# A change to a kernel

A Trainium2 kernel in Tile for eight cores. Each change is traced through the code before it is run; then its result is given, and at the end why.

## The inputs

From the reference program:

~~~python
kernel_name = 'mk_early_fusion_d1_tok_img512_r4_6033d2'
~~~

The reference program's inputs, by name, type and shape, before any split over the cores:

~~~text
x: bfloat16 [64, 3, 224, 224]
txt: bfloat16 [64, 128, 128]
L0_tok_W: bfloat16 [128, 2352]
L0_tok_b: bfloat16 [128]
L0_tok_class_token: bfloat16 [1, 128]
L0_tok_pos_embed: bfloat16 [65, 128]
L0_attn_W_qkv: bfloat16 [128, 256]
L0_attn_gn_qkv_scale: bfloat16 [256]
L0_attn_gn_qkv_bias: bfloat16 [256]
L0_attn_rel_emb: bfloat16 [32, 511]
L0_attn_gn_out_scale: bfloat16 [128]
L0_attn_gn_out_bias: bfloat16 [128]
L0_ffn_Wg: bfloat16 [128, 8]
L0_ffn_W1: bfloat16 [8, 128, 512]
L0_ffn_b1: bfloat16 [8, 512]
L0_ffn_W2: bfloat16 [8, 512, 128]
L0_ffn_b2: bfloat16 [8, 128]
~~~

## The kernel

This version passes the check below.

~~~python
from contextlib import nullcontext
import numpy as np
import ml_dtypes
from concourse import mybir, bass
AF = mybir.ActivationFunctionType
ALU = mybir.AluOpType
AX = mybir.AxisListType
F32 = mybir.dt.float32
I32 = mybir.dt.int32
BF = mybir.dt.bfloat16
L = 193
NT = 25
LI = 200
TK = 97
def input_shard_spec():
    A = ("core_a", "core_b", "hbm")
    return {"x": (A, None, None, None), "txt": (A, None, None)}
def _consts():
    p = np.arange(128)[:, None]
    n = np.arange(128)[None, :]
    ident = (p == n).astype(np.float32)
    cmat = ident - 1.0 / 128
    onesm = np.full((128, 128), 1.0 / 128, np.float32)
    maskq = (np.arange(16)[None, :] == p // 8).astype(np.float32)
    maskz = (((p % 32) // 16) == (np.arange(32)[None, :] % 2)).astype(np.float32)
    fold = np.zeros((128, 4, 2, 32), np.float32)
    r = np.arange(128)
    for hh in range(2):
        fold[r, r // 32, hh, hh * 16 + r % 16] = 1.0
    msub = ident.copy()
    msub[0, :] = -1.0
    msub[:, 0] = 0.0
    cb = np.concatenate([ident, cmat, onesm, maskq, maskz, fold.reshape(128, 256), msub], axis=1)
    g8 = (p // 8 == n // 8) / 8.0
    g4 = (p // 4 == n // 4) / 4.0
    h = (n % 64) // 8
    d = n % 8
    selq = (p == h * 16 + 8 + d).astype(np.float32)
    selk = (p == h * 16 + d).astype(np.float32)
    selb = [(p // 8 == b * 8 + n // 16).astype(np.float32) for b in range(2)]
    masks = (np.arange(8)[None, :] == p % 8).astype(np.float32)
    cf = np.concatenate([g8, g4, selq, selk], axis=1).astype(np.float32)
    cb = np.concatenate([cb] + selb + [masks], axis=1)
    return cb.astype(ml_dtypes.bfloat16), cf
def kernel(tc, ins, outs):
    nc = tc.nc
    out = outs[0]
    V, S, G, T = nc.vector, nc.scalar, nc.gpsimd, nc.tensor
    cb_np, cf_np = _consts()
    cb_d = nc.inline_tensor(cb_np, name="cbf16")
    cf_d = nc.inline_tensor(cf_np, name="cf32")
    with tc.sbuf_pool(name="cst", bufs=1) as cst, \
         tc.sbuf_pool(name="wk", bufs=1) as wk, \
         tc.tile_pool(name="dr", bufs=1, space=bass.MemoryType.DRAM) as dr, \
         tc.psum_pool(name="pa", bufs=3) as pa:
        def atile(shape, dt=F32):
            return pa.tile(shape, dt, name="a", tag="a")
        pq_cm = tc.psum_pool(name="pq", bufs=2)
        pt_cm = tc.psum_pool(name="pt", bufs=3)
        pq, ptp = pq_cm.__enter__(), pt_cm.__enter__()
        mainp = {}
        def ptile(shape, dt=F32):
            return pq.tile(shape, dt, name="q", tag="q")
        def ttile(shape, dt=F32):
            return ptp.tile(shape, dt, name="t", tag="t")
        def htile(shape, dt=F32):
            return mainp["h"].tile(shape, dt, name="h", tag="h")
        ET_ = mybir.EngineType
        man = tc.manual_schedule(engines={ET_.Activation, ET_.SP})
        man.__enter__()
        man_pe = tc.manual_schedule(engines={ET_.PE})
        man_pe.__enter__()
        su = wk
        t0_cm = tc.sbuf_pool(name="t0", bufs=1)
        t0 = t0_cm.__enter__()
        Wn = t0.tile([128, 2352], BF, name="Wn")
        xt = [t0.tile([84, 2, 8, 224], BF, name="xt", tag="xt", bufs=2) for p in range(2)]
        txt = su.tile([128, 8, 128], BF, name="txt")
        cb = cst.tile([128, cb_np.shape[1]], BF, name="cb")
        cf = cst.tile([128, 512], F32, name="cf")
        wn = cst.tile([128, 8, 32], BF, name="wn")
        pos = cst.tile([65, 128], BF, name="pos")
        pr = cst.tile([16, 128], BF, name="pr")
        RX = cst.tile([128, 217], BF, name="RX")
        RVa = t0.tile([128, 16, LI], BF, name="RVa")
        RVb = t0.tile([65, 16, LI], BF, name="RVb")
        RV0 = cst.tile([128, 4, NT, 32], BF, name="RV0")
        RV1 = cst.tile([65, 4, NT, 32], BF, name="RV1")
        W1 = t0.tile([128, 8, 512], BF, name="W1")
        W2 = cst.tile([128, 32, 128], BF, name="W2")
        W1r = t0.tile([128, 8, 512], BF, name="W1r")
        wg = cst.tile([128, 8], BF, name="wg")
        rel = ins["L0_attn_rel_emb"]
        nc.sync.dma_start(out=Wn[:], in_=ins["L0_tok_W"][:, :])
        def load_x(p, engs):
            if p >= 2:
                xt.append(t0.tile([84, 2, 8, 224], BF, name="xt", tag="xt", bufs=2))
            for b in range(2):
                for c in range(3):
                    engs[b].dma_start(out=xt[p][28 * c:28 * c + 28, b],
                                      in_=ins["x"][2 * p + b, c].rearrange("(y i) w -> i y w", i=28))
        S.dma_start(out=cb[:], in_=cb_d[:, :])
        load_x(0, (nc.sync, S))
        S.dma_start(out=pos[:], in_=ins["L0_tok_pos_embed"][:, :])
        S.dma_start(out=txt[:], in_=ins["txt"][:].rearrange("b t c -> t b c"))
        nc.sync.dma_start(out=wn[:], in_=ins["L0_attn_W_qkv"][:].rearrange("c (h t) -> c h t", h=8))
        nc.sync.dma_start(out=cf[:], in_=cf_d[:, :])
        G.dma_start(out=pr[0:1, :], in_=ins["L0_tok_class_token"][:, :])
        G.dma_start(out=pr[1:2, :], in_=ins["L0_tok_b"][:].unsqueeze(0))
        for r, nm in ((2, "L0_attn_gn_qkv_scale"), (4, "L0_attn_gn_qkv_bias")):
            v = ins[nm][:].rearrange("(o h t) -> o h t", o=1, h=8)
            dst = pr[r:r + 1, :].rearrange("o (h t) -> o h t", h=8)
            G.dma_start(out=dst[:, :, 0:8], in_=v[:, :, 8:16])
            G.dma_start(out=dst[:, :, 8:16], in_=v[:, :, 0:8])
            G.dma_start(out=pr[r + 1:r + 2, :].rearrange("o (h t) -> o h t", h=8), in_=v[:, :, 16:32])
        G.dma_start(out=pr[6:7, :], in_=ins["L0_attn_gn_out_scale"][:].unsqueeze(0))
        G.dma_start(out=pr[7:8, :], in_=ins["L0_attn_gn_out_bias"][:].unsqueeze(0))
        G.dma_start(out=pr[8:16, :], in_=ins["L0_ffn_b2"][:, :])
        G.dma_start(out=wg[:], in_=ins["L0_ffn_Wg"][:, :])
        for s in range(8):
            nc.sync.dma_start(out=RX[16 * s:16 * s + 16, :],
                        in_=bass.AP(tensor=rel, offset=25 * s, ap=[[511, 16], [1, 217]]))
        load_x(1, (nc.sync, nc.sync))
        def loads_rv():
            nc.sync.dma_start(out=RVa[:], in_=bass.AP(tensor=rel, offset=16 * 511, ap=[[1, 128], [511, 16], [1, LI]]))
            nc.sync.dma_start(out=RVb[:], in_=bass.AP(tensor=rel, offset=16 * 511 + 128, ap=[[1, 65], [511, 16], [1, LI]]))
        def loads_w1():
            nc.sync.dma_start(out=W1[:], in_=ins["L0_ffn_W1"][:].rearrange("e d f -> d e f"))
        def loads_w1r():
            nc.sync.dma_start(out=W1r[:], in_=bass.AP(tensor=ins["L0_ffn_W1"], offset=0, ap=[[0, 128], [128 * 512, 8], [1, 512]]))
        def loads_w2():
            nc.sync.dma_start(out=W2[:], in_=ins["L0_ffn_W2"][:].rearrange("e (k f) d -> f (e k) d", f=128))
        o = 0
        ident = cb[:, o:o + 128]; o += 128
        cmat = cb[:, o:o + 128]; o += 128
        onesm = cb[:, o:o + 128]; o += 128
        maskq = cb[:, o:o + 16]; o += 16
        maskz = cb[:, o:o + 32]; o += 32
        fold = cb[:, o:o + 256].rearrange("p (q k m) -> p q k m", q=4, k=2); o += 256
        msub = cb[:, o:o + 128]; o += 128
        g8, g4, selq, selk = (cf[:, 128 * k:128 * k + 128] for k in range(4))
        selb = [cb[:, o:o + 128], cb[:, o + 128:o + 256]]
        masks = cb[:, o + 256:o + 264]
        nhalf = cst.tile([128, 4], F32, name="nhalf")
        G.memset(nhalf[:], -0.5)
        ebase = cst.tile([128, 4], F32, name="ebase")
        G.memset(ebase[:], float(np.e))
        onec = cst.tile([128, 1], BF, name="onec")
        G.memset(onec[:], 1.0)
        S.preload_act_table_set("natural_log_exp_and_others")
        eps5 = cst.tile([128, 1], F32, name="eps5")
        eps4 = cst.tile([128, 1], F32, name="eps4")
        G.memset(eps5[:], 1e-5)
        G.memset(eps4[:], 1e-4)
        hT = [cst.tile([128, 2, 194], BF, name=f"hT{p}") for p in range(4)]
        XL = [cst.tile([128, 2, L], BF, name=f"XL{p}") for p in range(4)]
        LREL = [cst.tile([128, 16, LI], BF, name=f"LREL{k}") for k in range(2)]
        LQK = [cst.tile([128, 16, LI], BF, name=f"LQK{p}") for p in range(2)]
        maskqf = cst.tile([128, 16, L], BF, name="maskqf")
        QQ = [cst.tile([128, L], BF, name=f"QQ{p}") for p in range(4)]
        KR = [cst.tile([128, L], BF, name=f"KR{p}") for p in range(4)]
        VP0 = [cst.tile([128, 2, 8, 32], BF, name=f"VP0{p}") for p in range(4)]
        VP1 = [cst.tile([65, 2, 8, 32], BF, name=f"VP1{p}") for p in range(4)]
        for p in range(4):
            G.memset(VP0[p][:], 0.0)
            G.memset(VP1[p][:], 0.0)
        for p in range(4):
            G.memset(hT[p][:, :, L:194], 0.0)
        for k in range(2):
            G.memset(LQK[k][:, :, L:LI], 0.0)
        wA = cst.tile([128, 8, 16], BF, name="wA")
        wV = cst.tile([128, 8, 16], BF, name="wV")
        wQ = cst.tile([128, 8, 8], BF, name="wQ")
        wK = cst.tile([128, 8, 8], BF, name="wK")
        G.tensor_copy(wA[:, :, 0:8], wn[:, :, 8:16])
        G.tensor_copy(wA[:, :, 8:16], wn[:, :, 0:8])
        G.tensor_copy(wV[:], wn[:, :, 16:32])
        G.tensor_copy(wQ[:], wn[:, :, 0:8])
        G.tensor_copy(wK[:], wn[:, :, 8:16])
        scr = [dr.tile([2, 128, L], BF, name=f"scr{p}") for p in range(4)]
        wts = [cst.tile([128, 2, 4 * TK], BF, name=f"wt_{p}") for p in range(3)]
        hot0 = wts[2][:].rearrange("p i t -> p (i t)")[:, 0:512]
        V.memset(hot0, 0.0)
        for k in range(2):
            V.memset(LREL[k][:].rearrange("p a b -> p (a b)").bitcast(F32), 0.0)
        def warm(n):
            w = ttile([128, 512])
            for _ in range(n):
                T.matmul(w[:], lhsT=hot0[:, 0:128], rhs=hot0, start=True, stop=True)
        warm(10)
        WT = su.tile([84, 28, 128], BF, name="WT")
        Wv = Wn[:].rearrange("h (q j) -> h q j", j=28)
        def wt_part(k):
            wp = ttile([128, 1024], BF)
            for j in range(7):
                T.transpose(wp[0:84, 128 * j:128 * j + 128], Wv[:, :, 7 * k + j], ident)
            eng = V.tensor_copy if k % 2 == 0 else S.copy
            eng(WT[:, 7 * k:7 * k + 7, :], wp[0:84, 0:896].rearrange("p (j h) -> p j h", j=7))
        PT = cst.tile([128, 16], F32, name="PT")
        posT = cst.tile([128, 65], F32, name="posT")
        wgc = cst.tile([128, 8], BF, name="wgc")
        gos, gob = PT[:, 6:7], PT[:, 7:8]
        b2c = cst.tile([128, 1], F32, name="b2c")
        def params():
            ps = atile([128, 1024], BF)
            T.transpose(ps[:, 0:16], pr[:], ident[0:16, 0:16])
            T.transpose(ps[:, 16:81], pos[:], ident[0:65, 0:65])
            V.tensor_copy(PT[:], ps[:, 0:16])
            V.tensor_copy(posT[:], ps[:, 16:81])
        def params2():
            V.tensor_reduce(out=b2c[:], in_=PT[:, 8:16], axis=AX.X, op=ALU.add)
            V.tensor_scalar(out=b2c[:], in0=b2c[:], scalar1=2.0, scalar2=None, op0=ALU.mult)
            ps = atile([128, 64])
            T.matmul(ps[:, 0:8], lhsT=cmat, rhs=wg[:], start=True, stop=True)
            V.tensor_copy(wgc[:], ps[:, 0:8])
        def rsqrt(v, np_, n):
            G.tensor_tensor(out=v, in0=v, in1=nhalf[0:np_, 0:n], op=ALU.pow)
        def prep_a(p):
            h = hT[p]
            tile_ = ttile
            def words():
                tp = (tile_ if p else atile)([128, 1024], BF)
                for b in range(2):
                    T.transpose(tp[:, 128 * b:128 * b + 128], txt[:, 2 * p + b, :], ident)
                S.copy(h[:, :, 65:L], tp[:, 0:256].rearrange("p (b t) -> p b t", b=2))
            if p:
                words()
            pt = tile_([128, 2, 64])
            xv = xt[p][:].rearrange("q b y (w j) -> q (b y) w j", j=28)
            for j in range(28):
                T.matmul(pt[:].rearrange("h b (y w) -> h (b y) w", w=8), lhsT=WT[:, j, :], rhs=xv[:, :, :, j],
                         start=(j == 0), stop=(j == 27))
                if j % (14 if p == 1 else 7) == (13 if p == 1 else 6):
                    yield
            if p == 0:
                params()
                words()
            V.scalar_tensor_tensor(out=h[:, :, 1:65], in0=pt[:], scalar=PT[:, 1:2],
                                   in1=posT[:, 1:65].unsqueeze(1).to_broadcast([128, 2, 64]),
                                   op0=ALU.add, op1=ALU.mult)
            V.tensor_tensor(out=h[:, :, 0:1], in0=PT[:, 0:1].unsqueeze(1).to_broadcast([128, 2, 1]),
                            in1=posT[:, 0:1].unsqueeze(1).to_broadcast([128, 2, 1]), op=ALU.mult)
            yield
            hc = tile_([128, 2, L])
            T.matmul(hc[:], lhsT=cmat, rhs=h[:, :, 0:L], start=True, stop=True)
            sq = su.tile([128, 2, L], BF, name="sq", tag="sq", bufs=1)
            S.activation(sq[:], hc[:], AF.Square)
            yield
            va = tile_([128, 2, L])
            T.matmul(va[:], lhsT=onesm, rhs=sq[:], start=True, stop=True)
            rs = su.tile([128, 2, L], F32, name="rs", tag="rs", bufs=1)
            S.activation(rs[:], va[:], AF.Ln, bias=eps5[:])
            S.activation(rs[:], rs[:], AF.Exp, scale=-0.5)
            xl = XL[p]
            V.tensor_tensor(out=xl[:], in0=hc[:], in1=rs[:], op=ALU.mult)
            yield
        acs = {}
        def prep_b(p):
            xl = XL[p]
            def proj(w, rev):
                t = ptile([128, 2, L])
                T.matmul(t[:], lhsT=w[:].rearrange("c h e -> c (h e)"), rhs=xl[:, :, ::-1] if rev else xl[:], start=True, stop=True)
                return t
            st = wk.tile([128, 4, 6], F32, name="st", tag="st", bufs=2)
            mv = wk.tile([128, 4, 3], F32, name="mv", tag="mv", bufs=2)
            for c, w in ((0, wA), (1, wV)):
                t = proj(w, c)
                for b in range(2):
                    V.bn_stats(out=st[:, 2 * c + b], in_=t[:, b])
            for k in range(4):
                V.bn_aggr(out=mv[:, k, 0:2], in_=st[:, k])
            V.tensor_tensor(out=mv[:, :, 2], in0=mv[:, :, 0], in1=mv[:, :, 0], op=ALU.mult)
            yield
            gp = ptile([128, 64])
            T.matmul(gp[:, 0:12], lhsT=g8, rhs=mv[:].rearrange("p a b -> p (a b)"), start=True, stop=True)
            gs = wk.tile([128, 4, 3], F32, name="gs", tag="gs", bufs=2)
            V.tensor_copy(gs[:].rearrange("p a b -> p (a b)"), gp[:, 0:12])
            vg = wk.tile([128, 4], F32, name="vg", tag="vg", bufs=2)
            m2 = wk.tile([128, 4], F32, name="m2", tag="m2", bufs=2)
            V.tensor_tensor(out=m2[:], in0=gs[:, :, 0], in1=gs[:, :, 0], op=ALU.mult)
            V.tensor_tensor(out=vg[:], in0=gs[:, :, 1], in1=gs[:, :, 2], op=ALU.add)
            V.scalar_tensor_tensor(out=vg[:], in0=vg[:], scalar=1e-4, in1=m2[:], op0=ALU.add, op1=ALU.subtract)
            if True:
                S.activation(vg[:], vg[:], AF.Ln)
                S.activation(vg[:], vg[:], AF.Exp, scale=-0.5)
            else:
                rsqrt(vg[:], 128, 4)
            ac = acs[p] = wk.tile([128, 4, 2], F32, name=f"ac{p}")
            V.tensor_tensor(out=ac[:, :, 0].rearrange("p (k b) -> p k b", k=2), in0=vg[:].rearrange("p (k b) -> p k b", k=2),
                            in1=PT[:, 2:4].unsqueeze(2).to_broadcast([128, 2, 2]), op=ALU.mult)
            V.tensor_tensor(out=m2[:], in0=gs[:, :, 0], in1=ac[:, :, 0], op=ALU.mult)
            V.tensor_tensor(out=ac[:, :, 1].rearrange("p (k b) -> p k b", k=2),
                            in0=PT[:, 4:6].unsqueeze(2).to_broadcast([128, 2, 2]),
                            in1=m2[:].rearrange("p (k b) -> p k b", k=2), op=ALU.subtract)
            yield
            t = proj(wA, 0)
            qn = su.tile([128, 2, L], BF, name="qn", tag="qn", bufs=2)
            for b in range(2):
                if p >= 2:
                    S.activation(qn[:, b], t[:, b], AF.Identity, bias=ac[:, b, 1:2], scale=ac[:, b, 0:1])
                else:
                    V.tensor_scalar(out=qn[:, b], in0=t[:, b], scalar1=ac[:, b, 0:1], scalar2=ac[:, b, 1:2],
                                    op0=ALU.mult, op1=ALU.add)
            nc.sync.dma_start(out=scr[p][:].rearrange("b c t -> c b t"), in_=qn[:])
            if p < 2:
                fill_rel(p)
            gq = ptile([128, 64])
            T.matmul(gq[:, 0:4], lhsT=selq, rhs=ac[:, 0:2].rearrange("p a b -> p (a b)"), start=True, stop=True)
            T.matmul(gq[:, 4:8], lhsT=selk, rhs=ac[:, 0:2].rearrange("p a b -> p (a b)"), start=True, stop=True)
            aq = wk.tile([128, 2, 2], F32, name="aq", tag="aq", bufs=2)
            gqv = gq[:, 0:8].rearrange("p (q b c) -> p q b c", q=2, b=2)
            V.tensor_copy(aq[0:64], gqv[0:64, :, 0])
            V.tensor_copy(aq[64:128], gqv[64:128, :, 1])
            yield
            qk = ptile([128, 2, L])
            for c, w in ((0, wQ), (1, wK)):
                for b in range(2):
                    T.matmul(qk[64 * b:64 * b + 64, c], lhsT=w[:].rearrange("c h e -> c (h e)"),
                             rhs=xl[:, b, ::-1] if c else xl[:, b, :], start=True, stop=True)
            if True:
                S.activation(QQ[p][:], qk[:, 0], AF.Identity, bias=aq[:, 0, 1:2], scale=aq[:, 0, 0:1])
            else:
                V.tensor_scalar(out=QQ[p][:], in0=qk[:, 0], scalar1=aq[:, 0, 0:1], scalar2=aq[:, 0, 1:2], op0=ALU.mult, op1=ALU.add)
            V.tensor_scalar(out=KR[p][:], in0=qk[:, 1], scalar1=aq[:, 1, 0:1], scalar2=aq[:, 1, 1:2], op0=ALU.mult, op1=ALU.add)
            if p < 2:
                fill_qk(p)
            yield
        def prep_v(p):
            tile_ = atile if p else ptile
            ac = acs[p]
            t = tile_([128, 2, L])
            T.matmul(t[:], lhsT=wV[:].rearrange("c h e -> c (h e)"), rhs=XL[p][:, :, ::-1], start=True, stop=True)
            vn = su.tile([128, 2, L], BF, name="vn", tag="vn", bufs=2)
            for b in range(2):
                if p == 0:
                    S.activation(vn[:, b], t[:, b], AF.Identity, bias=ac[:, 2 + b, 1:2], scale=ac[:, 2 + b, 0:1])
                else:
                    V.tensor_scalar(out=vn[:, b], in0=t[:, b], scalar1=ac[:, 2 + b, 0:1], scalar2=ac[:, 2 + b, 1:2], op0=ALU.mult, op1=ALU.add)
            yield
            if p:
                yield 'gap'
                yield 'gap'
            vp = tile_([128, 4, 128], BF)
            for b in range(2):
                T.transpose(vp[:, b], vn[:, b, 0:128], ident)
                T.transpose(vp[0:65, 2 + b], vn[:, b, 128:L], ident)
            for b in range(2):
                for (dst, src) in ((VP0[p], vp[:, b]), (VP1[p], vp[0:65, 2 + b])):
                    for hh in range(2):
                        V.tensor_copy(dst[:, b].rearrange("p (g k) m -> p g k m", k=2)[:, :, hh, 16 * hh:16 * hh + 16],
                                      src.rearrange("p (g k d) -> p g k d", k=2, d=16)[:, :, hh])
            yield
        def fill_rel(p):
            for s in range(8):
                ni = min(25, L - 25 * s)
                nc.sync.dma_start(out=LREL[p % 2][16 * s:16 * s + 16, :, 25 * s:25 * s + ni],
                                  in_=scr[p][:, :, 25 * s:25 * s + ni].rearrange("b (h e) t -> e (b h) t", e=16))
        def fill_qk(p):
            (V if p < 1 else G).tensor_tensor(out=LQK[p % 2][:, :, 0:L], in0=QQ[p][:].unsqueeze(1).to_broadcast([128, 16, L]),
                                              in1=maskqf[:], op=ALU.mult)
        G.tensor_copy(maskqf[:], maskq.unsqueeze(2).to_broadcast([128, 16, L]))
        def relayout():
            for dst, src in ((RV0, RVa), (RV1, RVb)):
                for q in range(4):
                    for k in range(2):
                        G.tensor_copy(dst[:, q, :, 16 * k:16 * k + 16],
                                      src[:, :, 50 * q + 25 * k:50 * q + 25 * k + 25].rearrange("j d a -> j a d"))
                    yield
        Es, Ts = {}, {}
        def t_alloc(p):
            ET0 = wk.tile([128, NT, 128], BF, name="ET0", tag="ET0")
            ET1 = wk.tile([65, NT, 128], BF, name="ET1", tag="ET1")
            Z = wk.tile([128, NT, 32], BF, name="Z", tag="Z")
            Ts[p] = (ET0, ET1, Z)
        def chain_tile(p):
            return ttile if p == 0 else atile
        def flip(p, q):
            ET0, ET1, Z = Ts[p]
            E = Es[p]
            n = min(4, NT - 4 * q)
            ep = chain_tile(p)([128, 8, 128], BF)
            for k in range(n):
                T.transpose(ep[:, k], E[:, 4 * q + k, 0:128], ident)
                T.transpose(ep[0:65, 4 + k], E[:, 4 * q + k, 128:L], ident)
            V.tensor_copy(ET0[:, 4 * q:4 * q + n], ep[:, 0:n])
            (S.copy if p == 0 else V.tensor_copy)(ET1[:, 4 * q:4 * q + n], ep[0:65, 4:4 + n])
        def wve(p, q):
            ET0, ET1, Z = Ts[p]
            n = min(4, NT - 4 * q)
            wp = chain_tile(p)([128, 4, 32])
            for a in range(4 * q, 4 * q + n):
                for rv, et in ((RV0, ET0), (RV1, ET1)):
                    mv_ = et[:, a].rearrange("p (n s) -> p n s", s=8)
                    for g in range(4):
                        T.matmul(wp[32 * g:32 * g + 32, a - 4 * q].rearrange("p (n k) -> p n k", k=2), lhsT=rv[:, g, a],
                                 rhs=mv_[:, :, 2 * g:2 * g + 2], start=(et is ET0), stop=True,
                                 skip_group_check=True, tile_position=(0, 32 * g))
            V.tensor_tensor(out=Z[:, 4 * q:4 * q + n], in0=wp[:, 0:n],
                            in1=maskz.unsqueeze(1).to_broadcast([128, n, 32]), op=ALU.mult)
        def attn_t(p):
            t_alloc(p)
            for q in range(9):
                if q < 7:
                    flip(p, q)
                if q >= 2:
                    wve(p, q - 2)
                yield 'heavy'
        def first(p):
            lrel = LREL[p % 2][:].rearrange("p n i -> p (n i)").rearrange("p (n a) -> p n a", a=NT)
            lqk = LQK[p % 2][:].rearrange("p n i -> p (n i)").rearrange("p (n a) -> p n a", a=NT)
            E = Es[p] = wk.tile([128, NT, L], BF, name="E", tag="E", bufs=3)
            for g in range(13):
                n = min(2, NT - 2 * g)
                ps = atile([128, 2, L])
                for k in range(n):
                    a = 2 * g + k
                    T.matmul(ps[:, k], lhsT=lrel[:, :, a], rhs=RX[:, a:a + L], start=True, stop=False)
                    T.matmul(ps[:, k], lhsT=lqk[:, :, a], rhs=KR[p][:], start=False, stop=True)
                nm = wk.tile([128, 2], F32, name="nm", tag="nm", bufs=4)
                V.tensor_reduce(out=nm[:, 0:n], in_=ps[:, 0:n], axis=AX.X, op=ALU.max, negate=True)
                for k in range(n):
                    S.activation(E[:, 2 * g + k], ps[:, k], AF.Exp, bias=nm[:, k:k + 1])
                yield
        def attn_out(p, h2, wt):
            gaps = (5, 6, 2) if p else (2, 5, 2)
            tile_ = chain_tile(p)
            ET0, ET1, Z = Ts[p]
            RB = wk.tile([128, 2, LI], F32, name="RB", tag="RB")
            sm = tile_([128, 2, 256])
            for a in range(NT):
                T.matmul(sm[:, 0, a:a + 1], lhsT=ET0[:, a], rhs=onec[:], start=True, stop=False)
                T.matmul(sm[:, 0, a:a + 1], lhsT=ET1[:, a], rhs=onec[0:65], start=False, stop=True)
            rr = wk.tile([128, NT], F32, name="rr", tag="rr", bufs=2)
            V.reciprocal(out=rr[:], in_=sm[:, 0, 0:NT])
            rm = wk.tile([128, 8, NT], BF, name="rm", tag="rm", bufs=1)
            (V if p == 0 else G).tensor_tensor(out=rm[:], in0=rr[:].unsqueeze(1).to_broadcast([128, 8, NT]),
                            in1=masks.unsqueeze(2).to_broadcast([128, 8, NT]), op=ALU.mult)
            yield
            rb = tile_([128, 2, 256])
            for b in range(2):
                T.matmul(rb[:, b, 0:LI], lhsT=selb[b], rhs=rm[:].rearrange("p s a -> p (s a)"), start=True, stop=True)
            V.tensor_copy(RB[:], rb[:, :, 0:LI])
            yield 'av'
            st = wk.tile([128, 2, 6], F32, name="st2", tag="st2", bufs=2)
            mv = wk.tile([128, 2, 3], F32, name="mv2", tag="mv2", bufs=2)
            O = wk.tile([128, 2, LI], F32, name="O", tag="O", bufs=1)
            for b in range(2):
                av = tile_([128, 256])
                avv = av[:, 0:LI].rearrange("p (s a) -> p a s", a=NT)
                for kc in range(2):
                    for hh in range(2):
                        for g in range(4):
                            h = 2 * g + hh
                            lhsT, src = (VP0[p][:, b, h], ET0) if kc == 0 else (VP1[p][:, b, h], ET1)
                            T.matmul(avv[32 * g:32 * g + 32], lhsT=lhsT, rhs=src[:, :, 8 * (b * 8 + h):8 * (b * 8 + h) + 8],
                                     start=(kc == 0 and hh == 0), stop=True,
                                     skip_group_check=True, tile_position=(0, 32 * g))
                for hh in range(2):
                    for q in range(4):
                        for g in range(4):
                            bh = b * 8 + 2 * g + hh
                            T.matmul(avv[32 * g:32 * g + 32, :, 2 * q:2 * q + 2], lhsT=fold[:, q, hh],
                                     rhs=Z[:, :, 2 * bh:2 * bh + 2], start=False, stop=True,
                                     skip_group_check=True, tile_position=(0, 32 * g))
                V.tensor_tensor(out=O[:, b], in0=av[:, 0:LI], in1=RB[:, b], op=ALU.mult)
                V.bn_stats(out=st[:, b], in_=O[:, b, 0:L])
                V.bn_aggr(out=mv[:, b, 0:2], in_=st[:, b])
                yield
            V.tensor_tensor(out=mv[:, :, 2], in0=mv[:, :, 0], in1=mv[:, :, 0], op=ALU.mult)
            yield 'gap'
            gp = tile_([128, 64])
            T.matmul(gp[:, 0:6], lhsT=g4, rhs=mv[:].rearrange("p a b -> p (a b)"), start=True, stop=True)
            gs = wk.tile([128, 2, 3], F32, name="gs2", tag="gs2", bufs=2)
            V.tensor_copy(gs[:].rearrange("p a b -> p (a b)"), gp[:, 0:6])
            vg = wk.tile([128, 2], F32, name="vg2", tag="vg2", bufs=2)
            m2 = wk.tile([128, 2], F32, name="m22", tag="m22", bufs=2)
            V.tensor_tensor(out=m2[:], in0=gs[:, :, 0], in1=gs[:, :, 0], op=ALU.mult)
            V.tensor_tensor(out=vg[:], in0=gs[:, :, 1], in1=gs[:, :, 2], op=ALU.add)
            V.scalar_tensor_tensor(out=vg[:], in0=vg[:], scalar=1e-4, in1=m2[:], op0=ALU.add, op1=ALU.subtract)
            if p == 0:
                S.activation(vg[:], vg[:], AF.Ln)
                S.activation(vg[:], vg[:], AF.Exp, scale=-0.5)
            else:
                rsqrt(vg[:], 128, 2)
            av_ = wk.tile([128, 2], F32, name="ga", tag="ga", bufs=2)
            cv_ = wk.tile([128, 2], F32, name="gc", tag="gc", bufs=2)
            V.tensor_scalar(out=av_[:], in0=vg[:], scalar1=gos, scalar2=None, op0=ALU.mult)
            V.tensor_tensor(out=m2[:], in0=gs[:, :, 0], in1=av_[:], op=ALU.mult)
            V.tensor_scalar(out=cv_[:], in0=m2[:], scalar1=-1.0, scalar2=gob, op0=ALU.mult, op1=ALU.add)
            yield
            tmp = wk.tile([128, 2, L], F32, name="tmp", tag="tmp", bufs=1)
            for b in range(2):
                V.tensor_scalar(out=tmp[:, b], in0=O[:, b, 0:L], scalar1=av_[:, b:b + 1], scalar2=cv_[:, b:b + 1], op0=ALU.mult, op1=ALU.add)
            V.tensor_tensor(out=h2[:, :, 0:L], in0=tmp[:], in1=hT[p][:, :, 0:L], op=ALU.add)
            V.memset(h2[:, :, L:194], 0.0)
            for _ in range(gaps[0]):
                yield 'gap'
            yield 'ln2'
            tp = tile_([128, 4, 128], BF)
            lg = tile_([128, 64])
            for b in range(2):
                for k in range(2):
                    T.transpose(tp[0:TK, 2 * b + k], h2[:, b, k::2], ident)
                    T.matmul(lg[0:TK, 8 * (2 * b + k):8 * (2 * b + k) + 8], lhsT=h2[:, b, k::2], rhs=wgc[:], start=True, stop=True)
            st4 = wk.tile([128, 4, 6], F32, name="st4", tag="st4", bufs=2)
            mv4 = wk.tile([128, 4, 2], F32, name="mv4", tag="mv4", bufs=2)
            t8 = wk.tile([128, 4, 8], F32, name="t8", tag="t8", bufs=2)
            tps = wk.tile([128, 4, 128], BF, name="tps", tag="tps", bufs=1)
            V.tensor_copy(tps[0:TK], tp[0:TK])
            for k in range(4):
                V.bn_stats(out=st4[0:TK, k], in_=tps[0:TK, k])
            for k in range(4):
                V.bn_aggr(out=mv4[0:TK, k], in_=st4[0:TK, k])
            for k in range(4):
                V.max(out=t8[0:TK, k], in_=lg[0:TK, 8 * k:8 * k + 8])
            vv = wk.tile([128, 4], F32, name="vv", tag="vv", bufs=2)
            V.tensor_scalar(out=vv[0:TK], in0=mv4[0:TK, :, 1], scalar1=1e-5, scalar2=None, op0=ALU.add)
            dl = wk.tile([128, 4], F32, name="dl", tag="dl", bufs=2)
            V.tensor_tensor(out=dl[0:TK], in0=t8[0:TK, :, 1], in1=t8[0:TK, :, 0], op=ALU.subtract)
            rp = wk.tile([128, 2, 4], F32, name="rp", tag="rp", bufs=2)
            if p == 0:
                S.activation(vv[0:TK], vv[0:TK], AF.Ln)
                S.activation(vv[0:TK], vv[0:TK], AF.Exp, scale=-0.5)
                V.tensor_tensor(out=dl[0:TK], in0=dl[0:TK], in1=vv[0:TK, 0:4], op=ALU.mult)
                S.activation(dl[0:TK], dl[0:TK], AF.Exp)
                for _ in range(gaps[1]):
                    yield 'gap'
                th = wk.tile([128, 4], F32, name="th", tag="th", bufs=2)
                V.tensor_scalar(out=th[0:TK], in0=dl[0:TK], scalar1=1.0, scalar2=None, op0=ALU.add)
                V.reciprocal(out=th[0:TK], in_=th[0:TK])
                V.tensor_tensor(out=rp[0:TK, 0], in0=th[0:TK], in1=vv[0:TK, 0:4], op=ALU.mult)
                V.tensor_tensor(out=rp[0:TK, 1], in0=rp[0:TK, 0], in1=dl[0:TK], op=ALU.mult)
            else:
                rsqrt(vv[0:TK], TK, 4)
                V.tensor_tensor(out=dl[0:TK], in0=dl[0:TK], in1=vv[0:TK, 0:4], op=ALU.mult)
                hv = wk.tile([128, 2, 4], F32, name="hv", tag="hv", bufs=2)
                for i in range(2):
                    V.tensor_scalar(out=hv[0:TK, i], in0=vv[0:TK], scalar1=i - 0.5, scalar2=None, op0=ALU.mult)
                for _ in range(gaps[1] - 1):
                    yield 'gap'
                S.activation(dl[0:TK], dl[0:TK], AF.Tanh, scale=0.5)
                yield 'gap'
                for i in range(2):
                    V.scalar_tensor_tensor(out=rp[0:TK, i], in0=dl[0:TK], scalar=2.0 * i - 1.0, in1=hv[0:TK, i],
                                           op0=ALU.add, op1=ALU.mult)
            wi = wk.tile([128, 2, 4, 128], BF, name="wi", tag="wi", bufs=1)
            V.memset(wi[0:TK, :, :, 0:1], 1.0)
            for i in range(2):
                for k in range(4):
                    (G if p == 0 and k % 2 else V).tensor_scalar(out=wi[0:TK, i, k, 1:128], in0=tps[0:TK, k, 1:128], scalar1=mv4[0:TK, k, 0:1],
                                    scalar2=rp[0:TK, i, k:k + 1], op0=ALU.subtract, op1=ALU.mult)
            for _ in range(gaps[2]):
                yield 'gap'
            wtp = tile_([128, 8, TK + 1], BF)
            for i in range(2):
                for k in range(4):
                    T.transpose(wtp[:, 4 * i + k, 0:TK], wi[0:TK, i, k], ident[0:TK, 0:TK])
            V.tensor_copy(wt[:].rearrange("p i (k t) -> p (i k) t", k=4), wtp[:, :, 0:TK])
            yield
        W1p = cst.tile([128, 8, 512], BF, name="W1p")
        def prep_ffn():
            for e in range(8):
                G.tensor_tensor(out=W1p[:, e], in0=W1[:, e], in1=W1r[:, e], op=ALU.subtract)
                yield
            G.dma_start(out=W1p[0:1], in_=ins["L0_ffn_b1"][:].unsqueeze(0))
        NC4 = 4 * TK
        def ffn(p, wt, h2, snd):
            acc = mainp["o"].tile([128, NC4], F32, name="acc", tag="o")
            pend = []
            def mm2(after=None):
                ft, src = pend.pop(0)
                with tc.issue_after(after) if after is not None else nullcontext():
                    T.matmul(acc[:], lhsT=W2[:, ft], rhs=src, start=(ft == 0), stop=(ft == 31 and not pend))
            for ft in range(32):
                hp = htile([128, 2, 512])
                for i in range(2):
                    mm1 = T.matmul(hp[:, i, 0:NC4], lhsT=W1p[:, ft // 4, 128 * (ft % 4):128 * (ft % 4) + 128], rhs=wt[:, i], start=True, stop=True)
                if len(pend) > 4:
                    mm2(mm1.ins)
                hb = ff.tile([128, 2, NC4], BF, name="hb", tag="hb", bufs=6)
                S.activation(hb[:], hp[:, :, 0:NC4], AF.Gelu)
                if p == 3 and ft == 31:
                    pend += [(ft, hb[:, 0]), (ft, hb[:, 1])]
                    yield
                    break
                hs = ff.tile([128, NC4], BF, name="hs", tag="hs", bufs=7)
                (V if ft % 2 == 1 or (p == 3 and ft > 26) else G).tensor_tensor(out=hs[:], in0=hb[:, 0], in1=hb[:, 1], op=ALU.add)
                pend.append((ft, hs[:]))
                yield
            while pend:
                mm2()
            oT = ff.tile([128, 2, 2, TK], BF, name="oT", tag="oT", bufs=2)
            nb = len(snd)
            for m in range(nb):
                w = 4 // nb
                V.scalar_tensor_tensor(out=oT[:].rearrange("p b k t -> p (b k) t")[:, m * w:m * w + w],
                                       in0=acc[:].rearrange("p (k t) -> p k t", k=4)[:, m * w:m * w + w], scalar=b2c[:],
                                       in1=h2p(h2)[:, m * w:m * w + w], op0=ALU.add, op1=ALU.add)
                op = atile([128, 4, 128], BF)
                for k in range(w):
                    T.transpose(op[0:TK, k], oT[:, (m * w + k) // 2, k % 2], ident)
                V.tensor_copy(snd[m][:], op[0:TK, 0:w].rearrange("p k c -> p (k c)"))
            yield
        hperm = {}
        def h2p(h2):
            return hperm[id(h2)][:]
        def store(p, snd, rcv):
            ov = out[:].rearrange("(r q) t c -> q t r c", q=8)
            nb = len(snd)
            with tc.collective(replica_groups=[list(range(8))], shared_outs=[r[:] for r in rcv], sems=nb) as cc:
                sems = list(cc.sems)
                incs = [cc.remote_dma_broadcast_einops(rcv[m][:], snd[m][:], remote_sem=sems[m], repeat="R p f -> S p R f") for m in range(nb)]
                for m in range(nb):
                    cc.wait_inc(sems[m], incs[m], acquire=[rcv[m][:]])
            for b in range(2):
                src = rcv[b][:] if nb == 2 else rcv[0][:, :, 256 * b:256 * b + 256]
                dst = ov[2 * p + b]
                nc.sync.dma_start(out=dst[0:192].rearrange("(t k) r c -> t r k c", k=2).rearrange("t r k c -> t r (k c)"), in_=src[0:96])
                nc.sync.dma_start(out=dst[192:193], in_=src[96:97, :, 0:128])
        def run(*gens):
            gens = [iter(g) for g in gens]
            while gens:
                for g in list(gens):
                    try:
                        next(g)
                    except StopIteration:
                        gens.remove(g)
        def mix(main, side, ratio):
            acc = 0.0
            side_live = True
            for _ in main:
                acc += ratio
                while acc > 0 and side_live:
                    try:
                        acc -= 0.8 if next(side) == 'heavy' else 0.95
                    except StopIteration:
                        side_live = False
        h2s = [cst.tile([128, 2, 194], BF, name=f"h2_{p}") for p in range(3)]
        hps = [cst.tile([128, 4, TK], BF, name=f"hp_{p}") for p in range(3)]
        for k in range(3):
            hperm[id(h2s[k])] = hps[k]
        def rest(p):
            yield from attn_out(p, h2s[p % 3], wts[p % 3])
            h2 = h2s[p % 3]
            for b in range(2):
                G.tensor_copy(hps[p % 3][:, 2 * b:2 * b + 2, :], h2[:, b].rearrange("p (t k) -> p k t", k=2))
            done.add(p)
            yield
        held = []
        def until(g, mark):
            held.append(g)
            for x in g:
                yield x
                if x == mark:
                    return
        def seq(*gens):
            for g in gens:
                yield from g
        def gap(n):
            for _ in range(n):
                yield
        def filler(p):
            fill_rel(p)
            fill_qk(p)
            yield
        def both(*gens):
            live = [iter(g) for g in gens]
            while live:
                for y in list(live):
                    try:
                        yield next(y)
                    except StopIteration:
                        live.remove(y)
        def slow(g, n):
            for x in g:
                for _ in range(n):
                    yield x
        done = set()
        pa0 = prep_a(0)
        for k in range(3):
            wt_part(k)
        next(pa0)
        wt_part(3)
        run(pa0)
        loads_rv()
        load_x(2, (nc.sync, nc.sync))
        def heat(n, k):
            for _ in range(n):
                w = atile([128, 512])
                for _ in range(k):
                    T.matmul(w[:], lhsT=hot0[:, 0:128], rhs=hot0, start=True, stop=True)
                yield
        def drain(g):
            for _ in g:
                pass
        def fill(p):
            fill_rel(p)
            fill_qk(p)
            return
            yield
        def call(f):
            f()
            return
            yield
        run(seq(prep_b(0), prep_v(0)), prep_a(1), heat(0, 2))
        load_x(3, (nc.sync, nc.sync))
        pb1, pa2, pa3 = prep_b(1), prep_a(2), prep_a(3)
        run(relayout())
        params2()
        for g in (pb1, pa2, pa2, pb1, pa2, pa2, pa2):
            next(g, None)
        b2, b3 = prep_b(2), prep_b(3)
        chain0 = seq(attn_t(0), slow(rest(0), 2))
        pf = prep_ffn()
        def main():
            for k, x in enumerate(seq(first(0), first(1), first(2), first(3))):
                yield
                if k < 26:
                    w = ptile([128, 512])
                    T.matmul(w[:, 0:384], lhsT=hot0[:, 0:128], rhs=hot0[:, 0:384], start=True, stop=True)
                if k in (0, 2, 4, 6):
                    next(pb1, None)
                if k in (1, 3, 5):
                    next(pa2, None)
                if k == 0:
                    loads_w1()
                    loads_w1r()
                if 3 <= k <= 9:
                    next(pa3, None)
                if k == 10:
                    drain(pa2)
                    drain(pa3)
                    drain(pb1)
                if k in (10, 13, 16, 19):
                    next(b2, None)
                if k in (12, 15, 18, 21):
                    next(b3, None)
                if k == 16:
                    fill_rel(2)
                if k == 19:
                    fill_qk(2)
                if k == 26:
                    fill_rel(3)
                    fill_qk(3)
                    loads_w2()
                if k == 28:
                    drain(pf)
                if k >= 14:
                    next(chain0, None)
        drain(main())
        drain(chain0)
        t0_cm.__exit__(None, None, None)
        man_pe.__exit__(None, None, None)
        pt_cm.__exit__(None, None, None)
        pq_cm.__exit__(None, None, None)
        ph_cm = tc.psum_pool(name="ph", bufs=2)
        mainp["h"] = ph_cm.__enter__()
        po_cm = tc.psum_pool(name="po", bufs=1)
        mainp["o"] = po_cm.__enter__()
        ff_cm = tc.sbuf_pool(name="ff", bufs=1, reuse_waits="tile")
        ff = ff_cm.__enter__()
        def chain():
            for p in range(1, 4):
                yield from both(attn_t(p), prep_v(p))
                yield from rest(p)
        side = chain()
        for p in range(4):
            while p not in done:
                next(side)
            nb = 2 if p == 3 else 1
            snd = [ff.tile([TK, 512 // nb], BF, name="snd", tag=f"snd{nb}", bufs=2) for _ in range(nb)]
            mix(ffn(p, wts[p % 3], h2s[p % 3], snd), side, (1, 1, 1, 1)[p])
            rcv = [ff.tile([TK, 8, 512 // nb], BF, name="rcv", tag=f"rcv{nb}", bufs=2) for _ in range(nb)]
            store(p, snd, rcv)
        ff_cm.__exit__(None, None, None)
        po_cm.__exit__(None, None, None)
        ph_cm.__exit__(None, None, None)
        man.__exit__(None, None, None)
~~~

## The check

Each version is built for the chip and then run in the instruction-level simulator with its race detector on. The run must end, and the outputs must be finite and agree with the reference within bounds. A version can fail by a data race, a semaphore race, a deadlock, NaN or inf, wrong values, a read of memory that it has not written, or a refusal by the build. The simulator fills memory that was never written with NaN and refuses most reads of bytes that still belong to an earlier tile. Tile gives a tile its slot at its first write; tiles of one tag take their slots in the order in which the code first writes them, while other ready work may be reordered; a deadlock over slots is found when the kernel is built.

## Change 1, to the kernel above

~~~diff
--- before.py
+++ after.py
@@ -731,13 +731,13 @@
                     drain(pa2)
                     drain(pa3)
                     drain(pb1)
-                if k in (10, 13, 16, 19):
+                if k in (11, 14, 17, 20):
                     next(b2, None)
-                if k in (12, 15, 18, 21):
+                if k in (19, 21, 23, 25):
                     next(b3, None)
                 if k == 16:
                     fill_rel(2)
-                if k == 19:
+                if k == 21:
                     fill_qk(2)
                 if k == 26:
                     fill_rel(3)
~~~

### Trace

1. The hunks, in order.
 - `next(b2, None)` moves from k in (10, 13, 16, 19) to (11, 14, 17, 20). It touches tags q, st, mv, gs, vg, m2, qn and aq, and `ac2`, `scr[2]`, `QQ[2]`, `KR[2]`.
 - `next(b3, None)` moves from (12, 15, 18, 21) to (19, 21, 23, 25). It touches the same tags and `scr[3]`, `QQ[3]`, `KR[3]`.
 - `fill_qk(2)` moves from k == 19 to k == 21. It writes `LQK[0]`.
 - `if k == 16: fill_rel(2)` and the k == 26 block are context and stay.

2. Loop numbering. `first(p)` yields 13 times, so first(0) is k 0–12, first(1) 13–25, first(2) 26–38 and first(3) 39–51. The body for k runs after group k's code has been emitted. Group 0 of first(2) is therefore traced just before body 26, and group 0 of first(3) just before body 39.

3. Stages of `prep_b`. It has four yields.
 - Call 1: two `proj` calls, `bn_stats`, `bn_aggr`.
 - Call 2: `gp`, `gs`, `vg`, `ac`.
 - Call 3: `qn`, then `nc.sync.dma_start(out=scr[p][:].rearrange("b c t -> c b t"), in_=qn[:])`, then `gq` and `aq`.
 - Call 4: `qk`, `QQ[p]`, `KR[p]`.
 For p = 2 the `if p < 2:` guards skip the inner `fill_rel` and `fill_qk`, so the outer loop has to issue both.

4. b2 by hand, before the change. Calls land at k = 10, 13, 16 and 19. In body 16 `next(b2, None)` stands above `if k == 16:`, so call 3 writes `scr[2]` and `fill_rel(2)` follows in the same body. Body 19 has call 4 and then `fill_qk(2)`. There was no slack on `scr[2]`.

5. b2 by hand, after the change. k = 11 is call 1, k = 14 is call 2, k = 17 is call 3 and k = 20 is call 4. Has `scr[2]` been written when body 16 runs `fill_rel(2)`? Only calls 1 and 2 have run by then, and neither contains a write to `scr[p]`. The write is traced in body 17.

6. Can another line have written `scr[2]`? The name appears in its creation, `scr = [dr.tile([2, 128, L], BF, name=f"scr{p}") for p in range(4)]`, in the write in call 3 of `prep_b`, and in the read in `fill_rel`. No memset or other store reaches it. `prep_b(2)` is advanced only through `b2`, and `drain` at k == 10 covers pa2, pa3 and pb1, not b2. Nothing fills those bytes earlier.

7. Can the schedule put the later write ahead of the read? Tile derives dependencies from the access history in trace order, so the read at body 16 sees no earlier writer, and the write at body 17 becomes a write-after-read behind it. Both DMAs are also issued on `nc.sync`, and SP is under `manual_schedule`, so the eight fill DMAs precede the store on that queue. The read cannot acquire the data.

8. What the read brings. For s = 0, `scr[2][:, :, 0:25]` goes to `LREL[0][0:16, :, 0:25]`; for s = 7, ni = min(25, 193 − 175) = 18. All eight DMAs read a DRAM tile with no previous write, and hence no slot by first write. If the read were let through, NaN would go into `LREL[0]` and through `T.matmul(... lhsT=lrel[:, :, a], rhs=RX...)` into all of first(2). The unwritten read comes before that.

9. b3. k = 19, 21, 23 and 25 are calls 1 to 4. `scr[3]` is written at 23 and `QQ[3]` at 25. `fill_rel(3)` and `fill_qk(3)` run at 26, after both, and `LREL[1]` was last read by first(1) at k = 25. This hunk is in order.

10. `fill_qk(2)` at 21 follows `QQ[2]` at 20. `LQK[0]` was last read by first(0) at k = 12, and its next reader is traced before body 26. This is also in order.

11. Tags of two slots. b2's call 3 at 17 and call 4 at 20 overlap b3's call 1 at 19. `st`, `mv`, `gs`, `vg` and `m2` are consumed within calls 1 and 2 of their own generator, and b2 has passed those by k = 14. `aq` is held from 17 to 20 for b2 and from 23 to 25 for b3. Each `ptile` is read out within its own call. No slot cycle appears.

12. Forecast. Two of the three moves hold. The deciding fault is certain on every schedule: `fill_rel(2)` stayed at k == 16 while the only writer of `scr[2]` moved to k == 17. The expected first failure is a read of never-written memory.

Verdict before the run: it reads memory that it has not written, or goes out of bounds (chance of passing: 3 in 100).

### Result

The version produced NaN or inf.

~~~text
concourse.bass_interp.WorkerFailure: Worker process crashed during simulation: 1 (exit code 1), 2 (exit code 1), 3 (exit code 1), 4 (exit code 1), 5 (exit code 1), 6 (exit code 1), 7 (exit code 1), 8 (exit code 1)
Worker 1 raised bass_rust.NonfiniteError: scr2_239 has 6400 nan elements, 100%
(The other workers' errors are in this exception's `raised`, and on stderr.)
~~~

## Trying a fix

Steps 5 and 8 found this. The message's `scr2_239` is `scr[2]`, and 6400 = 16 * 16 * 25 is one full `fill_rel(2)` slice, 100% NaN. The repair must place that call after b2's third call at k == 17.

~~~diff
--- before.py
+++ after.py
@@ -736,5 +736,5 @@
                 if k in (19, 21, 23, 25):
                     next(b3, None)
-                if k == 16:
+                if k == 17:
                     fill_rel(2)
                 if k == 21:
~~~

In body 17 `next(b2, None)` stands above `fill_rel(2)`, so the store of `scr[2]` is traced before its eight reads, and they wait for it. `LREL[0]` was last read by first(0), whose last group precedes body 12, and is next read before body 26. The remaining risk is a fault hidden behind the NaN, such as a cycle between PE or Activation order and the two slots of tag q as b2 and b3 interleave; none shows in the code. Chance of passing: 94 in 100.

The patched version passed the check.

The run confirms that `fill_rel(2)` at k == 17 cures the fault, and that no hidden one shows in the simulator; the patched version was not run on a chip. All three moves of the change stay, and the order added is the one the data needs. It gives up only the fill's place one trip earlier. Any trip from 17 to 25 also lies between the store and first(2)'s first read.

## Why change 1 failed

Tile takes dependencies in trace order, so a reader traced before the buffer's writer does not wait for that write, and the write falls behind it. That memory never written holds NaN comes from the check's description. Before the change, `next(b2, None)` in body 16 stood above `fill_rel(2)`, which protected the read.

On a chip, `LREL[0]` would keep whatever DRAM held, and `first(2)` would multiply it.

The trace in hindsight. The forecast was right, and steps 5 and 6 decided it. The run settles that the unwritten read surfaces as a nonfinite source, before any output. Step 8's "hence no slot by first write" was inference, and the run does not bear it out: the build did finish, and the simulator read elements from the tile. Steps 9 to 11 cleared the other moves; the patched version passes with those moves kept, which supports them in the simulator, though no run tested one alone.

To carry over. When a generator's calls are moved to other loop trips, recount which call writes each buffer and compare its trip, and the order within the trip, with every hand-placed reader, moved or not, here `fill_rel(2)` against the third call of `b2`.
